# A change to a kernel

A Trainium2 kernel in raw Bass. Each change is traced through the code before it is run; then its result is given, and at the end why.

## The inputs

The reference program's inputs, by name, type and shape:

~~~text
L0_attn_hidden_states: float32 [4, 1024, 256]
L0_attn_cons_vec: float32 [16]
L0_attn_Wq: float32 [256, 256]
L0_attn_bq: float32 [256]
L0_attn_Wk: float32 [256, 256]
L0_attn_bk: float32 [256]
L0_attn_Wv: float32 [256, 256]
L0_attn_bv: float32 [256]
L0_attn_cg_W: float32 [256, 16]
L0_attn_cg_b: float32 [16]
L0_attn_am_W: float32 [16, 16]
L0_attn_am_b: float32 [16]
L0_attn_ca_Win: float32 [256, 768]
L0_attn_ca_bin: float32 [768]
L0_attn_ca_Wout: float32 [256, 256]
L0_attn_ca_bout: float32 [256]
L0_attn_mc_Win: float32 [256, 768]
L0_attn_mc_bin: float32 [768]
L0_attn_mc_Wout: float32 [256, 256]
L0_attn_mc_bout: float32 [256]
L0_attn_Wo: float32 [256, 256]
L0_attn_bo: float32 [256]
L0_ffn_router_w: float32 [256, 8]
L0_ffn_router_b: float32 [8]
L0_ffn_we_gate: float32 [8, 256, 256]
L0_ffn_we_up: float32 [8, 256, 256]
L0_ffn_we_down: float32 [8, 256, 256]
L1_attn_Wq: float32 [256, 256]
L1_attn_Wk: float32 [256, 256]
L1_attn_Wv: float32 [256, 256]
L1_attn_Wo: float32 [256, 256]
L1_attn_alpha_raw: float32 [1, 16, 1, 1]
L1_attn_beta_raw: float32 [1, 16, 1, 1]
L1_ffn_gate_w: float32 [16, 256]
L1_ffn_Wg: float32 [16, 1024, 256]
L1_ffn_Wu: float32 [16, 1024, 256]
L1_ffn_Wd: float32 [16, 256, 1024]
L1_ffn_Sg: float32 [512, 256]
L1_ffn_Su: float32 [512, 256]
L1_ffn_Sd: float32 [256, 512]
~~~

## The kernel

This version passes the check below. Parts that the changes do not touch are left out, as marked.

~~~python
import concourse.bass as bass
from concourse import mybir
from contextlib import ExitStack
F32 = mybir.dt.float32
BF16 = mybir.dt.bfloat16
I32 = mybir.dt.int32
ALU = mybir.AluOpType
ACT = mybir.ActivationFunctionType
AX = mybir.AxisListType
P = 128
B, T, D = 4, 1024, 256
N = B * T
KD = D // P
CH = 512
NCH = N // CH
TT = CH // P
H16, HD16 = 16, 16
H64, HD64 = 4, 64
CAUSAL_W = 0.7
META_W = (0.9 - 0.8) / 0.2 * 0.3
# ... lines 21 to 23 left out
class Steps:
    def __init__(self, sem, names, passed):
        self.passed = passed
        self.sem, self.names, self.n, self.at = sem, list(names), len(names), 0
        self.index = {x: k for k, x in enumerate(self.names)}
    def start(self, eng):
        eng.sem_inc(self.sem, self.n)
    def value(self, i, name, back=0):
        return (i + (1 - back)) * self.n + (self.index[name] + 1)
    def wait(self, eng, i, name, back=0, alone=False):
        eng.wait_ge(self.sem, self.value(i, name, back))
        if alone:
            apart(eng, self.passed)
    def done(self, ins, name):
        self.turn(name)
        return ins.then_inc(self.sem, 1)
# ... lines 40 to 45 left out
class Count:
    def __init__(self, sem):
        self.sem, self.base = sem, 0
    def wait(self, eng, value):
        eng.wait_ge(self.sem, self.base + value)
    def up(self, ins, by=1):
        return ins.then_inc(self.sem, by)
    def start(self, eng, by):
        eng.sem_inc(self.sem, by)
class Moves:
    def __init__(self, sem, n=1, credit=1):
        self.sem, self.n, self.credit = sem, n, credit
    def start(self, eng):
        eng.sem_inc(self.sem, 16 * self.n)
    def wait(self, eng, i, back=0):
        eng.wait_ge(self.sem, (i + (1 + self.credit - back)) * (16 * self.n))
# ... lines 62 to 81 stand in the diff
def column(v):
    return v.rearrange("(k p) -> p k", p=P)
# ... lines 84 to 87 left out
def load_all(eng, pairs, sem):
    for dst, src in pairs:
        eng.dma_start(dst, src, allow_slow_non_contiguous=True).then_inc(sem, 16)
    return 16 * len(pairs)
def fill_identity(nc, pool, ident, made, before=0):
    nc.gpsimd.memset(ident, 0.0).then_inc(made, 1)
    pool.wait_ge(made, before + 1)
    nc.gpsimd.affine_select(out=ident, in_=ident, compare_op=ALU.not_equal, fill=1.0, base=0,
                            pattern=[[-1, P]], channel_multiplier=1).then_inc(made, 1)
def split_exactly(nc, dve, steps, i, job, full, rest, parts):
    last = full
    for c, part in enumerate(parts):
        steps.done(nc.vector.tensor_copy(part, last), (*job, "part", c))
        if c + 1 < len(parts):
            steps.wait(dve, i, (*job, "part", c))
            steps.done(nc.vector.tensor_tensor(rest, last, part, ALU.subtract), (*job, "rest", c))
            steps.wait(dve, i, (*job, "rest", c))
            last = rest
def split_names(job, parts):
    names = []
    for c in range(parts):
        names.append((*job, "part", c))
        if c + 1 < parts:
            names.append((*job, "rest", c))
    return names
def project_hidden(nc, io, scr):
# ... lines 114 to 129 stand in the diff
        BANKS = 7
        bank = [st.ps(f"bank{i}", [P, CH]) for i in range(BANKS)]
        modps = st.ps("modps", [P, KD])
# ... lines 133 to 135 left out
        dve_names = []
        for job in jobs:
            dve_names += [job] * (job[1] not in on_act)
            dve_names += split_names(job, PARTS[job[1]]) if job[1] in PARTS else []
        mm = st.steps("mm", jobs)
        act_s = st.steps("act", [x for x in jobs if x[1] in on_act])
# ... lines 142 to 148 stand in the diff
        weights = [(w["q"][:], rows(io["L0_attn_Wq"])), (w["k"][:], rows(io["L0_attn_Wk"])), (w["mod"][:], rows(io["cg_W16"])),
                   (w["q2"][:], rows(ca)[:, :, 0:D]), (w["k2"][:], rows(ca)[:, :, D:2 * D]),
                   (wv[:, :, 0:D], rows(io["L0_attn_Wv"])), (wv[:, :, D:2 * D], rows(ca)[:, :, 2 * D:3 * D]),
# ... lines 152 to 159 left out
        def _(sp):
# ... lines 161 to 163 left out
            with sp.Fori(0, NCH // 2) as i:
                for j in range(2):
                    here = slice(j * CH, (j + 1) * CH)
                    for kind, n in PARTS.items():
                        for m in range(KD):
# ... lines 169 to 184 stand in the diff
            for m in range(KD):
                nc.tensor.matmul(modps[:, m:m + 1], am[:, m * P:(m + 1) * P], cons[:, :], start=True, stop=True)\
                    .then_inc(s_modps, 1)
            mm.start(pe)
            with pe.Fori(0, NCH // 2) as i:
                for n, job in enumerate(jobs):
# ... lines 191 to 193 left out
                    before, back = bank_before(jobs, BANKS, n)
                    emptied(before).wait(pe, i, before, back)
# ... lines 196 to 203 left out
        def _(act):
            act.wait_ge(s_modb, 2)
            act_s.start(act)
            with act.Fori(0, NCH // 2) as i:
                for n, job in enumerate(jobs):
                    j, kind, m = job
                    if kind not in on_act:
                        continue
                    mm.wait(act, i, job)
# ... lines 213 to 222 stand in the diff
        @block.vector
        def _(dve):
# ... lines 225 to 228 left out
            nc.vector.tensor_tensor(modb[:], modb[:], modps[:], ALU.add).then_inc(s_modb, 1)
            dve_s.start(dve)
# ... lines 231 to 237 stand in the diff
                    if kind == "q":
                        mm.wait(dve, i, job)
                        act_s.wait(dve, i, (j, "mod", m))
# ... lines 241 to 252 left out
        def _(pool):
            with pool.Fori(0, NCH // 2) as i:
                for j in range(2):
                    mm.wait(pool, i, (j, *LAST), back=1)
                    loaded[j].done(pool.dma_start(xT[j][:], rows(io["hT"])[:, :, bass.ts(i * 2 + j, CH)]))
def attention(nc, passed, counts, name, hd, q, k, parts_q, parts_k, v, out):
    SL, KT, HALF = 4, T // P, T // CH
    heads = N * D // T // hd
    GROUPS = heads // SL
    wide = hd == 64
    unit = 1 if wide else SL
    SHIFT = 64 if wide else 96
    NSH = 1 if wide else 2
    NLOAD = 7 if wide else 13
    SCALE = float(hd) ** -0.5
    with ExitStack() as ctx:
        st = Stage(nc, ctx, name, passed)
        dt = F32 if wide else BF16
        qs = [st.sb(f"q{s}", [SHIFT + NSH, T], dt) for s in range(SL)]
        ks = [st.sb(f"k{s}", [SHIFT + NSH, T], dt) for s in range(SL)]
# ... lines 273 to 275 left out
        VC = 96 if wide else 32
        vs = [st.sb(f"v{s}", [P, KT, VC]) for s in range(SL)]
        ident = st.sb("ident", [P, P], dt)
        probs = [st.sb(f"probs{s}", [P, T]) for s in range(4)]
        mx = st.sb("mx", [P, KT, HALF])
        mxr = st.sb("mxr", [P, KT])
        shift = [st.sb(f"shift{s}", [P, KT, NSH], dt) for s in range(2)]
        got = st.sb("got", [P, T])
        inv = st.sb("inv", [P, T])
        res = st.sb("res", [P, T])
        sc = [st.ps(f"scores{s}", [P, T]) for s in range(2)]
        sm = [st.ps(f"maxima{s}", [P, CH]) for s in range(HALF)]
        acc = st.ps("acc", [P, T])
        c = counts
        s_made, s_set, s_load = c["made"], c["set"], [c[f"load{s}"] for s in range(SL)]
        s_sm, s_red, s_fold, s_shift = c["maxima_scored"], c["reduced"], c["folded"], c["shift_ready"]
        s_mt, s_mtc = c["shift_turned"], c["shift_placed"]
        s_sc, s_exp, s_pv = c["scored"], c["exped"], c["values_done"]
        s_got, s_norm, s_nrm, s_st = c["got"], c["normed"], c["inverted"], c["stored"]
        block = st.block()
# ... lines 296 to 333 left out
            def store(g, j):
                u = g * (SL // unit) + j // unit
                s_norm.wait(sp, u + 2)
                if wide:
                    sp.dma_start(out[bass.ds(u * hd, hd), :], res[0:hd, :]).then_inc(s_st.sem, 16)
                else:
                    for x in range(SL):
                        for h in range(HALF):
                            at, cols = narrow_place(x, h)
                            sp.dma_start(out[bass.ds(u * (SL * hd) + x * hd, hd), h * CH:(h + 1) * CH], res[at:at + hd, cols]).then_inc(s_st.sem, 16)
# ... lines 344 to 381 left out
            def turn_shift(g, j):
                s_shift.wait(pe, g * SL + (j + 1))
                for h in range(HALF):
                    for t in range(KT // HALF):
                        last = nc.tensor.matmul(sm[h][SHIFT:SHIFT + NSH, t * P:(t + 1) * P],
                                                shift[j % 2][:, h * (KT // HALF) + t, :], ident[:], start=True, stop=True)
                    last.then_inc(s_mt.sem, 1)
# ... lines 389 to 430 left out
            def place_shift(g, j):
                s = j % SL
                for h in range(HALF):
                    s_mt.wait(act, g * (SL * HALF) + (j * HALF + h + 1))
                    nc.scalar.activation(qs[s][SHIFT:SHIFT + NSH, h * CH:(h + 1) * CH], sm[h][SHIFT:SHIFT + NSH, :],
                                         ACT.Copy).then_inc(s_mtc.sem, 1)
# ... lines 437 to 456 left out
        def _(dve):
# ... lines 458 to 461 left out
            PIECE = T // KT
# ... lines 463 to 512 left out
        def _(pool):
            fill_identity(nc, pool, ident[:], s_made.sem, s_made.base)
            s_norm.start(pool, 1)
            r = 64 if wide else P
            with pool.Fori(0, heads // unit) as u:
                s_nrm.wait(pool, u * (KT + 1) + (KT + 1))
                s_st.wait(pool, u * (16 * NST) + 16 * NST)
                nc.gpsimd.tensor_tensor(res[0:r, :], got[0:r, :], inv[0:r, :], ALU.mult).then_inc(s_norm.sem, 1)
        units = heads // unit
        added = {"made": 2, "set": 1, "maxima_scored": heads * KT * HALF, "reduced": heads * KT * HALF,
                 "folded": heads * (FOLD - 1), "shift_ready": heads, "shift_turned": heads * HALF, "shift_placed": heads * HALF,
                 "scored": heads * KT, "exped": heads * KT + EXP0, "values_done": heads * KT + PV0, "got": units + 1,
                 "normed": units + 1, "inverted": (KT + 1) * units, "stored": 16 * NST * (units + 1)}
        for x, n in added.items():
# ... lines 527 to 532 stand in the diff
    return {x: Count(ctx.enter_context(nc.semaphore("attention_" + x))) for x in names}
# ... lines 534 to 540 stand in the diff
        plain = [st.sb(f"plain{j}", [P, KD, CH]) for j in range(2)]
# ... lines 542 to 550 stand in the diff
        kinds = [(x, m) for x in ("mix", "q", "k") for m in range(KD)] + [("v", t) for t in range(TT)]
        jobs = [(j, *x) for j in range(2) for x in kinds]
# ... lines 553 to 566 stand in the diff
        weights = [(w["mix"][:], rows(io["L0_attn_ca_Wout"])), (w["q"][:], rows(win)[:, :, 0:D]), (w["k"][:], rows(win)[:, :, D:2 * D]),
                   (w["v"][:], rows(win)[:, :, 2 * D:3 * D]), (bias["mix"][:], column(io["L0_attn_ca_bout"])),
# ... lines 569 to 572 left out
        def _(sp):
# ... lines 574 to 576 left out
            with sp.Fori(0, B) as i:
                for j in range(2):
# ... lines 579 to 597 stand in the diff
                for j in range(2):
                    here = slice(j * CH, (j + 1) * CH)
                    dve_s.wait(pool, i, (j, "mix", KD - 1), back=1)
                    loaded[j].done(pool.dma_start(causal[j][:], rows(scr["ctx2"][bass.ds(i * D, D), here])))
                    loaded[j].done(pool.dma_start(plain[j][:], rows(scr["ctx1"][bass.ds(i * D, D), here])))
        @block.tensor
        def _(pe):
            pe.wait_ge(s_w, 16 * len(weights))
            mm.start(pe)
            with pe.Fori(0, B) as i:
                for n, job in enumerate(jobs):
# ... lines 609 to 613 left out
                    before, back = bank_before(jobs, BANKS, n)
# ... lines 615 to 624 left out
        def _(act):
            act.wait_ge(s_b, 1)
            act_s.start(act)
            with act.Fori(0, B) as i:
                for n, job in enumerate(jobs):
                    j, kind, m = job
                    if kind == "v":
                        continue
                    mm.wait(act, i, job)
                    if kind == "mix":
# ... lines 635 to 644 stand in the diff
            dve.wait_ge(s_w, 16 * len(weights))
            nc.vector.tensor_scalar(b_scaled[:], bias["mix"][:], CAUSAL_W, None, ALU.mult).then_inc(s_b, 1)
            dve_s.start(dve)
            with dve.Fori(0, B) as i:
                for n, job in enumerate(jobs):
                    j, kind, m = job
                    if kind == "mix":
                        act_s.wait(dve, i, job)
                        if m == 0:
                            loaded[j].wait(dve, i)
                            stored["mix"].wait(dve, 2 * i + j, back=1)
# ... lines 656 to 658 left out
                    elif kind == "v":
                        if m == 0:
# ... lines 661 to 671 stand in the diff
def norm_start(nc, dve, dve_s, i, j, y, stats, mv, var, tiles=TT, summed=True):
    for t in range(tiles):
# ... lines 674 to 676 left out
    for t in range(tiles):
        dve_s.wait(dve, i, (j, "stats", t), alone=True)
# ... lines 679 to 681 left out
def norm_end(nc, dve, dve_s, act_s, i, j, y, mv, std, inv, out, tiles=TT):
# ... lines 683 to 688 left out
def meta_output(nc, io, scr):
    with ExitStack() as ctx:
        st = Stage(nc, ctx, "close", scr["passed"])
        w = {x: st.sb("w_" + x, [P, KD, D]) for x in ("mix", "out")}
        b_mix, b_scaled, b_out = st.sb("b_mix", [P, KD]), st.sb("b_scaled", [P, KD]), st.sb("b_out", [P, D])
        ident = st.sb("ident", [P, P])
        plain = [st.sb(f"plain{j}", [P, KD, CH]) for j in range(2)]
        meta = [st.sb(f"meta{j}", [P, KD, CH]) for j in range(2)]
# ... lines 697 to 703 left out
        var, std, inv = st.sb("var", [P, TT]), st.sb("std", [P, TT]), st.sb("inv", [P, TT])
        BANKS = 8
        bank = [st.ps(f"bank{i}", [P, CH]) for i in range(BANKS)]
# ... lines 707 to 709 left out
        act_names, dve_names = [], []
# ... lines 711 to 713 left out
        act_s, dve_s = st.steps("act", act_names), st.steps("dve", dve_names)
        pool_s = st.steps("pool", [(j, t) for j in range(2) for t in range(TT)])
        taken = lambda job: (dve_s, (job[0], "summed", job[2])) if job[1] == "out" else (act_s, job)
        loaded = [st.moves(f"loaded{j}", 3, credit=0) for j in range(2)]
        stored, storedT = st.moves("stored"), st.moves("storedT")
        s_w, s_b, s_made = st.sem("weights"), st.sem("bias"), st.sem("made")
        block = st.block()
# ... lines 721 to 827 left out
def experts_top2(nc, io, scr):
    E = 8
    NONE = 3e38
    with ExitStack() as ctx:
        st = Stage(nc, ctx, "top2", scr["passed"])
        wg, wu, wd = (st.sb(n, [P, E, KD, D]) for n in ("wg", "wu", "wd"))
        wr, br = st.sb("wr", [P, KD, E]), st.sb("br", [P, E])
        first = st.sb("first", [P, E])
        ident = st.sb("ident", [P, P])
        xT = [st.sb(f"xT{j}", [P, KD, CH]) for j in range(2)]
        x = [st.sb(f"x{j}", [P, TT, D]) for j in range(2)]
        logit, eq, rank, sel1, sel2, rest = (st.sb(n, [P, TT, E]) for n in ("logit", "eq", "rank", "sel1", "sel2", "rest"))
# ... lines 840 to 846 left out
        var, std, inv = st.sb("var", [P, TT]), st.sb("std", [P, TT]), st.sb("inv", [P, TT])
        bank = [st.ps(f"bank{i}", [P, CH]) for i in range(8)]
# ... lines 849 to 859 left out
        act_names, dve_names = [], []
# ... lines 861 to 869 left out
        mm, act_s, dve_s = st.steps("mm", jobs), st.steps("act", act_names), st.steps("dve", dve_names)
# ... lines 871 to 879 left out
        loaded = [st.moves(f"loaded{j}", 2, credit=0) for j in range(2)]
        stored, storedT = st.moves("stored"), st.moves("storedT")
        s_w, s_made = st.sem("weights"), st.sem("made")
        block = st.block()
# ... lines 884 to 900 left out
        def _(pool):
            fill_identity(nc, pool, ident[:], s_made)
            nc.gpsimd.iota(first[:], pattern=[[-1, E]], base=E, channel_multiplier=0, allow_small_or_imprecise_dtypes=True).then_inc(s_made, 1)
            with pool.Fori(0, NCH // 2) as i:
                for j in range(2):
                    chunk = bass.ts(i * 2 + j, CH)
                    mm.wait(pool, i, (j, "g", E - 1, KD - 1), back=1)
                    mm.wait(pool, i, (j, "u", E - 1, KD - 1), back=1)
                    loaded[j].done(pool.dma_start(xT[j][:], rows(scr["x1T"])[:, :, chunk]))
                    dve_s.wait(pool, i, (j, "acc", 0, TT - 1), back=1)
                    loaded[j].done(pool.dma_start(x[j][:], scr["x1"][chunk, :].rearrange("(t p) n -> p t n", p=P)))
# ... lines 912 to 997 left out
                    step("rest", V.scalar_tensor_tensor(rest[:], sel1[:], -NONE, logit[:], ALU.mult, ALU.add))
# ... lines 999 to 1028 left out
HP = H16 // HH
# ... lines 1030 to 1036 left out
def memory_projections(nc, io, scr):
    with ExitStack() as ctx:
        st = Stage(nc, ctx, "mproj", scr["passed"])
        wq, wkv = st.sb("wq", [P, KD, D]), st.sb("wkv", [P, KD, 2 * D])
        ident = st.sb("ident", [P, P])
# ... lines 1042 to 1046 left out
        length2, length, bounded, inv = (st.sb(n, [P, TT * H16]) for n in ("length2", "length", "bounded", "inv"))
        A = st.sb("A", [P, HH, SUB, HP, SUB])
        S = st.sb("S", [P, HH, SUB, HP * HD16])
# ... lines 1050 to 1052 left out
        bank = [st.ps(f"bank{i}", [P, CH]) for i in range(8)]
# ... lines 1054 to 1070 left out
        dve_names = []
# ... lines 1072 to 1078 left out
        act_s, dve_s = st.steps("act", act_names), st.steps("dve", dve_names)
        pool_s = st.steps("pool", [("far", n) for n in range(len(far))] + [(x, i) for i in range(SUB - 1, 0, -1) for x in ("share", "rows")])
        PARTS = ((0, 0, HP), (1, 0, HP // 2), (1, HP // 2, HP))
        loaded = st.moves("loaded", credit=0)
        stored = {x: st.moves("stored_" + x, HH if x in ("v", "s") else 1) for x in ("q", "v", "kT", "s")}
        s_w, s_made, s_alpha = st.sem("weights"), st.sem("made"), st.sem("alpha")
        block = st.block()
# ... lines 1086 to 1123 left out
        by_token = lambda out, i: out[:, 0:HP * i * HD16].rearrange("p (h j e) -> p h j e", h=HP, e=HD16)
# ... lines 1125 to 1257 left out
    G = nc.gpsimd
    G.memset(blocks, 1.0).then_inc(made, 1)
    pool.wait_ge(made, before + 1)
    G.affine_select(out=blocks, in_=blocks, compare_op=ALU.is_ge, fill=0.0, base=0, pattern=[[-HD16, HP]], channel_multiplier=1).then_inc(made, 1)
    pool.wait_ge(made, before + 2)
    G.affine_select(out=blocks, in_=blocks, compare_op=ALU.is_ge, fill=0.0, base=HD16 - 1, pattern=[[HD16, HP]], channel_multiplier=-1).then_inc(made, 1)
def memory_steps(nc, io, scr):
    SPC = C64 // SUB
    W = 32
    with ExitStack() as ctx:
        st = Stage(nc, ctx, "steps", scr["passed"])
# ... lines 1269 to 1281 left out
        s_w, s_made, s_gate, s_zero = st.sem("raw"), st.sem("made"), st.sem("gates"), st.sem("zeroed")
        steps = [(j, u) for j in range(2) for u in range(SPC)]
        before = lambda j, u: (steps[steps.index((j, u)) - 1], (j, u) == (0, 0))
        mm = st.steps("mm", [(*s, x, h) for s in steps for x, h in (("Y", 0), ("N", 1), ("N", 0), ("Y", 1))])
        dve_names = []
# ... lines 1287 to 1289 left out
        dve_s = st.steps("dve", dve_names)
        pool_s = st.steps("pool", ["v0", "v1"])
        act_s = st.steps("act", ["kT0", "kT1"])
        ROWS, KEYS = 2 * B, HH
        loaded = [st.moves(f"loaded{j}", ROWS + KEYS) for j in range(2)]
        stored = [st.moves(f"stored{j}") for j in range(2)]
        block = st.block()
# ... lines 1297 to 1321 left out
        def _(pool):
            fill_blocks(nc, pool, blocks[:], s_made, 0)
            pool.wait_ge(s_gate, 3)
            nc.gpsimd.tensor_scalar(beta_row[:].rearrange("p (h d) -> p h d", d=HD16), beta[:].unsqueeze(2).broadcast_to([P, H16, HD16]),
                                    2.0, None, ALU.mult).then_inc(s_gate, 1)
            pool.wait_ge(s_gate, 4)
            pool_s.start(pool)
            with pool.Fori(0, NC64 // 2) as i:
                for j in range(2):
                    loaded[j].wait(pool, i)
                    pool_s.done(nc.gpsimd.tensor_tensor(v[j][:], v[j][:], beta_row[:].unsqueeze(1).broadcast_to([P, SPC, D]), ALU.mult), f"v{j}")
        @block.scalar
        def _(act):
            act.wait_ge(s_w, 32)
            nc.scalar.activation(gates[:], raw[:], ACT.Sigmoid).then_inc(s_gate, 1)
            nc.scalar.activation(beta[:], beta[:], ACT.Sigmoid).then_inc(s_gate, 1)
            act.wait_ge(s_gate, 3)
            act_s.start(act)
            with act.Fori(0, NC64 // 2) as i:
                for j in range(2):
                    loaded[j].wait(act, i)
                    for half in range(HH):
                        last = nc.scalar.mul(kT[j][:, half], kT[j][:, half], gates[:, half:half + 1])
                    act_s.done(last, f"kT{j}")
# ... lines 1346 to 1371 left out
        def _(dve):
            V = nc.vector
# ... lines 1374 to 1409 left out
def chunk_attention(nc, io, scr):
    J = 4
    MEM_W = 0.1
    SCALE = float(HD16) ** -0.5
    NEG = -3e38
    PAIRS = H16 // 2
    with ExitStack() as ctx:
        st = Stage(nc, ctx, "chunk", scr["passed"])
        wo = st.sb("wo", [P, KD, D])
        ident = st.sb("ident", [P, P])
        blocks = st.sb("blocks", [P, HP])
        blocksm = st.sb("blocksm", [P, HP])
        causal = st.sb("causal", [P, C64])
# ... lines 1423 to 1431 left out
        s1, s2, probs = (two(n, [P, H16, C64]) for n in ("s1", "s2", "probs"))
        normed = each("pnorm", [P, H16, C64])
        mx, sums, rec = (two(n, [P, H16]) for n in ("mx", "sums", "rec"))
# ... lines 1435 to 1439 left out
        var, std, inv = st.sb("var", [P, J]), st.sb("std", [P, J]), st.sb("inv", [P, J])
        scores = st.ps("scores", [P, H16, C64])
# ... lines 1442 to 1451 left out
        alone = lambda x: [(j, x) for j in range(J)]
        pe_order = order(["scores", "mem"], []) + order(["turn"], ["ctx", "out"]) + alone("newT")
        act_order = order(["mem"], ["probs"]) + order(["probsT"], ["ctxT"]) + [(0, "sqrt")] + alone("newT")
        first, later = ("s1", "mx", "s2"), ("sums", "rec", "normed")
        mm, act_s = st.steps("mm", pe_order), st.steps("act", act_order)
        dve_s = st.steps("dve", order(first, later) + [(0, "summed", j) for j in range(J)] + norm_names(0, J))
        pool_s = st.steps("pool", order(["kexp", "mexp"], []))
        NL = 5 + 4
        loaded = [st.moves(f"loaded{j}", NL, credit=1) for j in range(J)]
# ... lines 1461 to 1604 left out
        def _(dve):
            V = nc.vector
# ... lines 1607 to 1645 left out
NE = 16
FE = 4 * D
FS = 2 * D
CAP = N * 2 // NE
CT = CAP // P
NT = N // P
def shared_expert_and_choice(nc, io, scr):
    F = NT * NE
    VALS = 5
# ... lines 1655 to 2041 left out
def final_norm(nc, io, scr):
    with ExitStack() as ctx:
# ... lines 2044 to 2047 left out
        var, std, inv = st.sb("var", [P, TT]), st.sb("std", [P, TT]), st.sb("inv", [P, TT])
# ... lines 2049 to 2053 left out
        by_token = lambda a, i, j: a[bass.ts(2 * i + j, CH), :].rearrange("(t p) n -> p t n", p=P)
        @block.sync
        def _(sp):
            for s in loaded:
                s.start(sp)
            with sp.Fori(0, NCH // 2) as i:
                for j in range(2):
                    dve_s.wait(sp, i, (j, "normed", TT - 1), back=1)
                    loaded[j].done(sp.dma_start(y[j][:], by_token(scr["acc"], i, j)))
        @block.scalar
        def _(act):
# ... lines 2065 to 2067 left out
            with act.Fori(0, NCH // 2) as i:
                for j in range(2):
                    dve_s.wait(act, i, (j, "eps"))
                    act_s.done(nc.scalar.activation(std[:], var[:], ACT.Sqrt), (j, "sqrt"))
                    dve_s.wait(act, i, (j, "normed", TT - 1))
                    stored[j].done(act.dma_start(by_token(io["out"], i, j), new[j][:]))
            for s in stored:
                s.wait(act, NCH // 2 - 1)
        @block.vector
        def _(dve):
            dve_s.start(dve)
            with dve.Fori(0, NCH // 2) as i:
                for j in range(2):
                    loaded[j].wait(dve, i)
                    norm_start(nc, dve, dve_s, i, j, y[j], stats, mv, var, summed=False)
                    stored[j].wait(dve, i, back=1)
                    norm_end(nc, dve, dve_s, act_s, i, j, y[j], mv, std, inv, new[j])
def build(nc, io):
# ... lines 2086 to 2096 stand in the diff
    ctx = ExitStack()
    passed, counts = ctx.enter_context(nc.semaphore("passed")), attention_counts(nc, ctx)
# ... lines 2099 to 2107 stand in the diff
    memory_steps(nc, io, scr)
    chunk_attention(nc, io, scr)
# ... lines 2110 to 2140 left out
~~~

## The check

Each version is built for the chip and then run in the instruction-level simulator with its race detector on. The run must end, and the outputs must be finite and agree with the reference within bounds. A version can fail by a data race, a semaphore race, a deadlock, NaN or inf, wrong values, a read of memory that it has not written, or a refusal by the build. The simulator fills memory that was never written with NaN and refuses most reads of bytes that still belong to an earlier tile. The race detector takes semaphore waits and drains, with what follows from them, as order. Queue order serves between TensorE's matmuls and transposes, except in the row-tile case below; on another engine it does not order a compute instruction's write after an earlier compute instruction's read, whatever the distance. It also counts as data races, when nothing orders them, two engines on one PSUM bank and 32-partition quadrant, reads included; two matmuls from different row tiles of one tiling mode into one bank and quadrant; and two Pool instructions in which different Q7 cores both read or both write the same 16 partitions, the cores being counted from each operand's start partition. A wait on an engine's compute instruction covers its earlier compute instructions. Most reads of SBUF or PSUM bytes last written under another tensor's name are refused, padding included.

## Change 1, to the kernel above

~~~diff
--- before.py
+++ after.py
@@ -62,20 +62,33 @@
     def done(self, dma):
         return dma.then_inc(self.sem, 16)
 class Stage:
-    def __init__(self, nc, ctx, name, passed):
+    def __init__(self, nc, ctx, name, passed, cleared=False):
         self.nc, self.ctx, self.name = nc, ctx, name
-        self.passed = passed
+        self.passed, self.sems, self.cleared = passed, [], cleared
     def sb(self, name, shape, dt=F32):
         return self.ctx.enter_context(self.nc.sbuf_tensor(f"{self.name}_{name}", shape, dt))
     def ps(self, name, shape, dt=F32):
         return self.ctx.enter_context(self.nc.psum_tensor(f"{self.name}_{name}", shape, dt))
     def sem(self, name):
-        return self.ctx.enter_context(self.nc.semaphore(f"{self.name}_{name}"))
+        if not self.cleared:
+            return self.nc.alloc_semaphore(f"{self.name}_{name}")
+        sem = self.ctx.enter_context(self.nc.semaphore(f"{self.name}_{name}"))
+        self.sems.append(sem)
+        return sem
     def steps(self, name, names):
         return Steps(self.sem(name), names, self.passed)
     def moves(self, name, n=1, credit=1):
         return Moves(self.sem(name), n, credit)
+    def clear(self):
+        numbers = sorted(x.num for x in self.sems)
+        first = 0
+        for n in range(1, len(numbers) + 1):
+            if n == len(numbers) or numbers[n] != numbers[n - 1] + 1:
+                self.nc.gpsimd.sem_clear(range(numbers[first], numbers[n - 1] + 1))
+                first = n
     def block(self):
+        if self.cleared:
+            self.ctx.callback(self.clear)
         return self.ctx.enter_context(self.nc.Block())
 def rows(w):
     return w.rearrange("(k p) n -> p k n", p=P)
@@ -114,16 +127,18 @@
     with ExitStack() as ctx:
         st = Stage(nc, ctx, "proj", scr["passed"])
         T_KINDS = ("mod", "q", "k", "q2", "k2")
-        PARTS = {"q": 3, "k": 3, "q2": 2, "k2": 2}
+        PARTS = {"q": 3, "k": 3}
+        WHOLE = ("q2", "k2")
         w = {x: st.sb("w_" + x, [P, KD, D]) for x in T_KINDS}
         wv = st.sb("wv", [P, KD, 2 * D])
-        bias = {x: st.sb("b_" + x, [P, KD]) for x in PARTS}
+        bias = {x: st.sb("b_" + x, [P, KD]) for x in (*PARTS, *WHOLE)}
         bv = st.sb("bv", [P, 2 * D])
         am, cons = st.sb("am", [16, D]), st.sb("cons", [16, 1])
         cgb, amb, modb = st.sb("cgb", [P, KD]), st.sb("amb", [P, KD]), st.sb("modb", [P, KD])
         xT = [st.sb(f"xT{j}", [P, KD, CH]) for j in range(2)]
         mod = st.sb("mod", [P, KD, CH])
         full = {x: st.sb(x + "_full", [P, KD, CH]) for x in PARTS}
+        whole = {x: [st.sb(f"{x}_whole{j}", [P, KD, CH]) for j in range(2)] for x in WHOLE}
         part = {x: st.sb(x + "_part", [P, KD, n, CH], BF16) for x, n in PARTS.items()}
         rest = st.sb("rest", [P, CH])
         v = st.sb("v", [P, TT, 2 * D])
@@ -142,7 +157,8 @@
         dve_s = st.steps("dve", dve_names)
         emptied = lambda job: act_s if job[1] in on_act else dve_s
         loaded = [st.moves(f"loaded{j}", credit=0) for j in range(2)]
-        stored = {x: st.moves(f"stored_{x}", n) for x, n in {"q": KD, "k": KD, "q2": KD + 1, "k2": KD + 1, "v": 2 * TT}.items()}
+        stored = {x: st.moves(f"stored_{x}", n) for x, n in {"q": KD, "k": KD, "v": 2 * TT}.items()}
+        stored |= {(x, j): st.moves(f"stored_{x}{j}") for x in WHOLE for j in range(2)}
         s_w, s_modps, s_modb = st.sem("weights"), st.sem("modps"), st.sem("modb")
         block = st.block()
         ca, cab = io["L0_attn_ca_Win"], io["L0_attn_ca_bin"]
@@ -169,16 +185,17 @@
                             dve_s.wait(sp, i, split_names((j, kind, m), n)[-1])
                             stored[kind].done(sp.dma_start(
                                 scr[kind + "_part"][:, bass.ds(i * D + m * P, P), here].rearrange("c p n -> p c n"), part[kind][:, m]))
-                        if n == 2:
-                            stored[kind].done(sp.dma_start(rows(scr[kind][bass.ds(i * D, D), here]), full[kind][:]))
+                    for kind in WHOLE:
+                        act_s.wait(sp, i, (j, kind, KD - 1), alone=True)
+                        stored[kind, j].done(sp.dma_start(rows(scr[kind][bass.ds(i * D, D), here]), whole[kind][j][:]))
                     dve_s.wait(sp, i, (j, *LAST))
                     for t in range(TT):
-                        for dst, cols in ((scr["v"], slice(0, D)), (scr["v2"], slice(D, 2 * D))):
-                            stored["v"].done(sp.dma_start(
-                                dst[bass.ds(i * 4, 4), j * CH + t * P:j * CH + (t + 1) * P, :].rearrange("g p c -> p g c"),
-                                v[:, t, cols].rearrange("p (g c) -> p g c", c=64)))
-            for s in stored.values():
-                s.wait(sp, NCH - 1)
+                        stored["v"].done(sp.dma_start(
+                            scr["v"][bass.ds(i * 4, 4), j * CH + t * P:j * CH + (t + 1) * P, :].rearrange("g p c -> p g c"),
+                            v[:, t, 0:D].rearrange("p (g c) -> p g c", c=64)))
+                        stored["v"].done(sp.dma_start(scr["v2"][bass.ds(i * T + j * CH + t * P, P), :], v[:, t, D:2 * D]))
+            for x, s in stored.items():
+                s.wait(sp, NCH - 1 if x in (*PARTS, "v") else NCH // 2 - 1)
         @block.tensor
         def _(pe):
             pe.wait_ge(s_w, 16 * len(weights))
@@ -213,10 +230,13 @@
                     if kind == "mod":
                         dve_s.wait(act, i, (1 - j, "q", m), back=1 - j)
                         ins = nc.scalar.activation(mod[:, m, :], bank[n % BANKS][:], ACT.Sigmoid, bias=modb[:, m:m + 1])
+                    elif kind in WHOLE:
+                        if m == 0:
+                            stored[kind, j].wait(act, i, back=1)
+                        ins = nc.scalar.activation(whole[kind][j][:, m, :], bank[n % BANKS][:], ACT.Identity,
+                                                   bias=bias[kind][:, m:m + 1])
                     else:
                         dve_s.wait(act, i, split_names((1 - j, kind, m), PARTS[kind])[-1], back=1 - j)
-                        if kind != "k" and m == 0:
-                            stored[kind].wait(act, 2 * i + j, back=1)
                         ins = nc.scalar.activation(full[kind][:, m, :], bank[n % BANKS][:], ACT.Identity,
                                                    bias=bias[kind][:, m:m + 1])
                     act_s.done(ins, job)
@@ -231,7 +251,7 @@
             with dve.Fori(0, NCH // 2) as i:
                 for n, job in enumerate(jobs):
                     j, kind, m = job
-                    if kind == "mod":
+                    if kind == "mod" or kind in WHOLE:
                         continue
                     if m == 0:
                         stored[kind].wait(dve, 2 * i + j, back=1)
@@ -527,6 +547,233 @@
             counts[x].base += n
         for x in s_load:
             x.base += 16 * NLOAD * GROUPS
+def pair_attention(nc, scr, name, q, k, v, out):
+    PAIRS, KT, HALF = B * 2, T // P, 2
+    HALVES = PAIRS * HALF
+    UNITS = HALVES * KT
+    AHEAD = 12
+    SCALE = HD64 ** -0.5
+    heads = ((0, slice(0, 64)), (1, slice(64, 128)))
+    with ExitStack() as ctx:
+        st = Stage(nc, ctx, name, scr["passed"], cleared=True)
+        SLOTS = 3
+        qs = [st.sb(f"q{s}", [P, T]) for s in range(SLOTS)]
+        ks = [st.sb(f"k{s}", [P, T]) for s in range(SLOTS)]
+        vs = [st.sb(f"v{s}", [P, KT, P]) for s in range(SLOTS)]
+        ident = st.sb("ident", [P, P], BF16)
+        ones, ones16 = st.sb("ones", [P, 64]), st.sb("ones16", [P, P], BF16)
+        NPROBS = 4
+        probs = [st.sb(f"probs{s}", [P, 2, CH]) for s in range(NPROBS)]
+        mx = [st.sb(f"mx{s}", [P, TT, 2, 2]) for s in range(2)]
+        least = [st.sb(f"least{s}", [P, TT, 2]) for s in range(2)]
+        shift = [st.sb(f"shift{s}", [P, TT, P], BF16) for s in range(2)]
+        shiftT = [st.sb(f"shiftT{s}", [P, CH], BF16) for s in range(2)]
+        total = [st.sb(f"total{s}", [P, 2, CH]) for s in range(2)]
+        got, sums, inv = st.sb("got", [P, CH]), st.sb("sums", [P, CH]), st.sb("inv", [P, CH])
+        res = [st.sb(f"res{s}", [P, CH]) for s in range(2)]
+        sm = st.ps("maxima", [P, 2, CH])
+        sc = [st.ps(f"scores{s}", [P, 2, CH]) for s in range(2)]
+        acc, aux = st.ps("acc", [P, CH]), st.ps("aux", [P, CH])
+        s_made, s_set = st.sem("made"), st.sem("set")
+        s_load = [st.sem(f"load{s}") for s in range(SLOTS)]
+        s_max, s_red, s_low, s_shift = st.sem("maxima_scored"), st.sem("reduced"), st.sem("lowest"), st.sem("shift_ready")
+        s_turn, s_placed = st.sem("shift_turned"), st.sem("shift_placed")
+        s_sc, s_exp, s_val = st.sem("scored"), st.sem("exped"), st.sem("values_done")
+        s_add, s_tot, s_sum = st.sem("probs_added"), st.sem("totalled"), st.sem("sums_out")
+        s_got, s_inv, s_res, s_st = st.sem("acc_out"), st.sem("inverted"), st.sem("normed"), [st.sem(f"stored{s}") for s in range(2)]
+        block = st.block()
+        NL = 3
+        PIECES = 4
+        unit = lambda u: (u // 16, u // KT, u // KT % HALF, u % KT)
+        def loaded(eng, p):
+            eng.wait_ge(s_load[p % SLOTS], (p // SLOTS + 1) * 16 * NL)
+        def store(sp, g):
+            sp.wait_ge(s_res, g + 1)
+            sp.dma_start(out[g // 2 * P:(g // 2 + 1) * P, g % 2 * CH:(g % 2 + 1) * CH], res[g % 2][:]).then_inc(s_st[g % 2], 16)
+        @block.sync
+        def _(sp):
+            for p in range(PAIRS):
+                s, r = p % SLOTS, slice(p * P, (p + 1) * P)
+                if p >= SLOTS:
+                    sp.wait_ge(s_val, (p - SLOTS + 1) * 16)
+                sp.dma_start(qs[s][:], q[r, :]).then_inc(s_load[s], 16)
+                sp.dma_start(ks[s][:], k[r, :]).then_inc(s_load[s], 16)
+                sp.dma_start(vs[s][:], v[p // 2 * T:(p // 2 + 1) * T, p % 2 * P:(p % 2 + 1) * P].rearrange("(t p) c -> p t c", p=P)).then_inc(s_load[s], 16)
+                if p >= SLOTS:
+                    for g in (2 * (p - SLOTS), 2 * (p - SLOTS) + 1):
+                        store(sp, g)
+            for g in range(2 * (PAIRS - SLOTS), HALVES):
+                store(sp, g)
+            for s in s_st:
+                sp.wait_ge(s, 16 * (HALVES // 2))
+        @block.tensor
+        def _(pe):
+            def maxima(m):
+                p, g, h, x = unit(m)
+                s, t, half = p % SLOTS, h * TT + x // 2, x % 2
+                if m % 16 == 0:
+                    loaded(pe, p)
+                if m:
+                    pe.wait_ge(s_red, m)
+                for a, r in heads:
+                    last = nc.tensor.matmul(sm[:, a, :], qs[s][r, t * P:(t + 1) * P], ks[s][r, half * CH:(half + 1) * CH], start=True, stop=True)
+                last.then_inc(s_max, 1)
+            def turn_shift(g):
+                pe.wait_ge(s_shift, g + 1)
+                if g >= 1:
+                    pe.wait_ge(s_placed, g)
+                if g >= 2:
+                    pe.wait_ge(s_sum, g - 1)
+                for t in range(TT):
+                    last = nc.tensor.matmul(aux[:, t * P:(t + 1) * P], shift[g % 2][:, t, :], ident[:], start=True, stop=True)
+                last.then_inc(s_turn, 1)
+            def scores(u):
+                p, g, h, t = unit(u)
+                s, cols = p % SLOTS, slice(h * CH, (h + 1) * CH)
+                if u >= 2:
+                    pe.wait_ge(s_exp, u - 1)
+                for a, r in heads:
+                    nc.tensor.matmul(sc[u % 2][:, a, :], ks[s][r, t * P:(t + 1) * P], qs[s][r, cols], start=True, stop=False)
+                if t == 0:
+                    pe.wait_ge(s_placed, g + 1)
+                for a, r in heads:
+                    last = nc.tensor.matmul(sc[u % 2][:, a, :], ones16[r, :], shiftT[g % 2][r, :], start=False, stop=True)
+                last.then_inc(s_sc, 1)
+            def values(u):
+                p, g, h, t = unit(u)
+                pe.wait_ge(s_exp, u + 1)
+                if t == 0 and g:
+                    pe.wait_ge(s_got, g)
+                for a, r in heads:
+                    last = nc.tensor.matmul(acc[r, :], vs[p % SLOTS][:, t, r], probs[u % NPROBS][:, a, :], start=(t == 0), stop=(t == KT - 1))
+                last.then_inc(s_val, 1)
+            def sum_keys(g):
+                pe.wait_ge(s_add, (g + 1) * (KT - 1))
+                pe.wait_ge(s_placed, min(g + 2, HALVES))
+                if g:
+                    pe.wait_ge(s_sum, g)
+                for a, r in heads:
+                    last = nc.tensor.matmul(aux[r, :], ones[:], total[g % 2][:, a, :], start=True, stop=True)
+                last.then_inc(s_tot, 1)
+            pe.wait_ge(s_made, 2)
+            pe.wait_ge(s_set, 1)
+            for m in range(AHEAD):
+                maxima(m)
+                if m == 9:
+                    turn_shift(0)
+            for u in range(UNITS):
+                g, t = u // KT, u % KT
+                scores(u)
+                if u + AHEAD < UNITS:
+                    maxima(u + AHEAD)
+                if u:
+                    values(u - 1)
+                if t == 2 and g:
+                    sum_keys(g - 1)
+                if t == 5 and g + 1 < HALVES:
+                    turn_shift(g + 1)
+            values(UNITS - 1)
+            sum_keys(HALVES - 1)
+        @block.scalar
+        def _(act):
+            def place_shift(g):
+                act.wait_ge(s_turn, g + 1)
+                if g >= 2:
+                    act.wait_ge(s_sc, (g - 1) * KT)
+                nc.scalar.activation(shiftT[g % 2][:], aux[:], ACT.Copy).then_inc(s_placed, 1)
+            def sums_out(g):
+                act.wait_ge(s_tot, g + 1)
+                if g:
+                    act.wait_ge(s_inv, g * PIECES)
+                nc.scalar.activation(sums[:], aux[:], ACT.Copy).then_inc(s_sum, 1)
+            def acc_out(g):
+                act.wait_ge(s_val, (g + 1) * KT)
+                if g:
+                    act.wait_ge(s_res, g)
+                nc.scalar.activation(got[:], acc[:], ACT.Copy).then_inc(s_got, 1)
+            place_shift(0)
+            for u in range(UNITS):
+                g, t = u // KT, u % KT
+                act.wait_ge(s_sc, u + 1)
+                if u >= NPROBS:
+                    act.wait_ge(s_val, u - NPROBS + 1)
+                    before = u - NPROBS
+                    act.wait_ge(s_add, before // KT * (KT - 1) + max(before % KT, 1))
+                nc.scalar.activation(probs[u % NPROBS][:], sc[u % 2][:], ACT.Exp, scale=SCALE).then_inc(s_exp, 1)
+                if t == 0 and g:
+                    acc_out(g - 1)
+                if t == 2 and g:
+                    sums_out(g - 1)
+                if t == 5 and g + 1 < HALVES:
+                    place_shift(g + 1)
+            acc_out(HALVES - 1)
+            sums_out(HALVES - 1)
+        @block.vector
+        def _(dve):
+            V = nc.vector
+            for s in range(2):
+                V.memset(shift[s][:], 0.0)
+            V.memset(ones[:], 1.0)
+            V.memset(ones16[:], 1.0).then_inc(s_set, 1)
+            dve.wait_ge(s_set, 1)
+            def reduce(m):
+                g, x = m // KT, m % KT
+                dve.wait_ge(s_max, m + 1)
+                V.tensor_reduce(mx[g % 2][:, x // 2, :, x % 2], sm[:], AX.X, ALU.max).then_inc(s_red, 1)
+            def make_shift(g):
+                dve.wait_ge(s_red, (g + 1) * KT)
+                if g >= 2:
+                    dve.wait_ge(s_turn, g - 1)
+                to = shift[g % 2][:].rearrange("p t (a c) -> p t a c", a=2)
+                V.tensor_reduce(to[:, :, :, 0], mx[g % 2][:], AX.X, ALU.max, negate=True)
+                V.tensor_reduce(least[g % 2][:], mx[g % 2][:], AX.X, ALU.max, negate=True).then_inc(s_low, 1)
+                dve.wait_ge(s_low, g + 1)
+                V.tensor_tensor(to[:, :, :, 1], least[g % 2][:], to[:, :, :, 0], ALU.subtract).then_inc(s_shift, 1)
+            def invert(g, piece):
+                if piece == 0:
+                    dve.wait_ge(s_sum, g + 1)
+                    if g:
+                        dve.wait_ge(s_res, g)
+                cols = slice(piece * P, (piece + 1) * P)
+                V.reciprocal(inv[:, cols], sums[:, cols]).then_inc(s_inv, 1)
+            for m in range(AHEAD):
+                reduce(m)
+                if m % KT == KT - 1:
+                    make_shift(m // KT)
+            for u in range(UNITS):
+                g, t = u // KT, u % KT
+                m = u + AHEAD
+                if m < UNITS:
+                    reduce(m)
+                    if m % KT == KT - 1:
+                        make_shift(m // KT)
+                if t >= 3 and t < 3 + PIECES and g:
+                    invert(g - 1, t - 3)
+            for piece in range(PIECES):
+                invert(HALVES - 1, piece)
+        @block.gpsimd
+        def _(pool):
+            G = nc.gpsimd
+            fill_identity(nc, pool, ident[:], s_made)
+            def norm(g):
+                pool.wait_ge(s_inv, (g + 1) * PIECES)
+                pool.wait_ge(s_got, g + 1)
+                if g >= 2:
+                    pool.wait_ge(s_st[g % 2], 16 * (g // 2))
+                G.tensor_tensor(res[g % 2][:], got[:], inv[:], ALU.mult).then_inc(s_res, 1)
+            for u in range(UNITS):
+                g, t = u // KT, u % KT
+                pool.wait_ge(s_exp, u + 1)
+                if t == 1:
+                    if g >= 2:
+                        pool.wait_ge(s_tot, g - 1)
+                    G.tensor_tensor(total[g % 2][:], probs[(u - 1) % NPROBS][:], probs[u % NPROBS][:], ALU.add).then_inc(s_add, 1)
+                elif t:
+                    pool.wait_ge(s_add, g * (KT - 1) + t - 1)
+                    G.tensor_tensor(total[g % 2][:], total[g % 2][:], probs[u % NPROBS][:], ALU.add).then_inc(s_add, 1)
+                if t == KT - 1 and g:
+                    norm(g - 1)
+            norm(HALVES - 1)
 def attention_counts(nc, ctx):
     names = ("made", "set", "load0", "load1", "load2", "load3", "maxima_scored", "reduced", "folded", "shift_ready", "shift_turned",
              "shift_placed", "scored", "exped", "values_done", "got", "normed", "inverted", "stored")
@@ -534,7 +781,7 @@
 def mix_and_project(nc, io, scr):
     with ExitStack() as ctx:
         st = Stage(nc, ctx, "mix", scr["passed"])
-        PARTS = {"q": 2, "k": 2}
+        WHOLE = ("q", "k")
         w = {x: st.sb("w_" + x, [P, KD, D]) for x in ("mix", "q", "k", "v")}
         bias = {x: st.sb("b_" + x, [P, KD]) for x in ("mix", "q", "k")}
         bv, b_scaled = st.sb("bv", [P, D]), st.sb("b_scaled", [P, KD])
@@ -542,9 +789,7 @@
         causal = [st.sb(f"causal{j}", [P, KD, CH]) for j in range(2)]
         share = st.sb("share", [P, KD, CH])
         mixed = [st.sb(f"mixed{j}", [P, KD, CH]) for j in range(2)]
-        full = {x: st.sb(x + "_full", [P, KD, CH]) for x in PARTS}
-        part = {x: st.sb(x + "_part", [P, KD, 2, CH], BF16) for x in PARTS}
-        rest = st.sb("rest", [P, CH])
+        whole = {x: [st.sb(f"{x}_whole{j}", [P, KD, CH]) for j in range(2)] for x in WHOLE}
         v = st.sb("v", [P, TT, D])
         BANKS = 8
         bank = [st.ps(f"bank{i}", [P, CH]) for i in range(BANKS)]
@@ -553,14 +798,13 @@
         dve_names = []
         for j, kind, m in jobs:
             dve_names += [(j, kind, m)] * (kind in ("mix", "v"))
-            dve_names += split_names((j, kind, m), 2) if kind in PARTS else []
         mm = st.steps("mm", jobs)
         act_s = st.steps("act", [x for x in jobs if x[1] != "v"])
         dve_s = st.steps("dve", dve_names)
         emptied = lambda job: dve_s if job[1] == "v" else act_s
         loaded = [st.moves(f"loaded{j}", 2, credit=0) for j in range(2)]
-        stored = {"q": st.moves("stored_q", KD + 1), "k": st.moves("stored_k", KD + 1), "v": st.moves("stored_v", TT),
-                  "mix": st.moves("stored_mix", 1)}
+        stored = {"v": st.moves("stored_v"), "mix": st.moves("stored_mix", 1)}
+        stored |= {(x, j): st.moves(f"stored_{x}{j}") for x in WHOLE for j in range(2)}
         s_w, s_b = st.sem("weights"), st.sem("bias")
         block = st.block()
         win, bin_ = io["L0_attn_mc_Win"], io["L0_attn_mc_bin"]
@@ -579,19 +823,13 @@
                     here = slice(j * CH, (j + 1) * CH)
                     dve_s.wait(sp, i, (j, "mix", KD - 1), alone=True)
                     stored["mix"].done(sp.dma_start(rows(scr["mixed"][bass.ds(i * D, D), here]), mixed[j][:]))
-                    for kind in PARTS:
-                        for m in range(KD):
-                            dve_s.wait(sp, i, split_names((j, kind, m), 2)[-1], alone=True)
-                            stored[kind].done(sp.dma_start(
-                                scr[kind + "3_part"][:, bass.ds(i * D + m * P, P), here].rearrange("c p n -> p c n"), part[kind][:, m]))
-                        stored[kind].done(sp.dma_start(rows(scr[kind + "3"][bass.ds(i * D, D), here]), full[kind][:]))
+                    for kind in WHOLE:
+                        act_s.wait(sp, i, (j, kind, KD - 1), alone=True)
+                        stored[kind, j].done(sp.dma_start(rows(scr[kind + "3"][bass.ds(i * D, D), here]), whole[kind][j][:]))
                     dve_s.wait(sp, i, (j, *LAST), alone=True)
-                    for t in range(TT):
-                        stored["v"].done(sp.dma_start(
-                            scr["v3"][bass.ds(i * 4, 4), j * CH + t * P:j * CH + (t + 1) * P, :].rearrange("g p c -> p g c"),
-                            v[:, t, :].rearrange("p (g c) -> p g c", c=64)))
-            for s in stored.values():
-                s.wait(sp, NCH - 1)
+                    stored["v"].done(sp.dma_start(scr["v3"][bass.ds(i * T + j * CH, CH), :].rearrange("(t p) n -> p t n", p=P), v[:]))
+            for x, s in stored.items():
+                s.wait(sp, NCH - 1 if x in ("v", "mix") else NCH // 2 - 1)
         @block.gpsimd
         def _(pool):
             with pool.Fori(0, B) as i:
@@ -635,10 +873,9 @@
                         dve_s.wait(act, i, (1 - j, "mix", m), back=1 - j)
                         ins = nc.scalar.activation(share[:, m, :], bank[n % BANKS][:], ACT.Identity, bias=b_scaled[:, m:m + 1], scale=CAUSAL_W)
                     else:
-                        dve_s.wait(act, i, split_names((1 - j, kind, m), 2)[-1], back=1 - j)
                         if m == 0:
-                            stored[kind].wait(act, 2 * i + j, back=1)
-                        ins = nc.scalar.activation(full[kind][:, m, :], bank[n % BANKS][:], ACT.Identity, bias=bias[kind][:, m:m + 1])
+                            stored[kind, j].wait(act, i, back=1)
+                        ins = nc.scalar.activation(whole[kind][j][:, m, :], bank[n % BANKS][:], ACT.Identity, bias=bias[kind][:, m:m + 1])
                     act_s.done(ins, job)
         @block.vector
         def _(dve):
@@ -661,11 +898,6 @@
                             stored["v"].wait(dve, 2 * i + j, back=1)
                         mm.wait(dve, i, job)
                         dve_s.done(nc.vector.tensor_tensor(v[:, m, :], bank[n % BANKS][:, 0:D], bv[:], ALU.add), job)
-                    else:
-                        if m == 0:
-                            stored[kind].wait(dve, 2 * i + j, back=1)
-                        act_s.wait(dve, i, job)
-                        split_exactly(nc, dve, dve_s, i, job, full[kind][:, m, :], rest[:], [part[kind][:, m, c, :] for c in range(2)])
 def norm_names(j, tiles=TT):
     return [(j, "stats", t) for t in range(tiles)] + [(j, "aggr", t) for t in range(tiles)] + [(j, "eps"), (j, "inverse")]\
         + [(j, "normed", t) for t in range(tiles)]
@@ -2086,11 +2318,11 @@
     def d(name, shape, dt=F32):
         return nc.dram_tensor("scratch_" + name, shape, dt, kind="Internal").ap()
     by_head, by_feature, by_token, values = (B * D, T), (D, N), (N, D), (B * H64, T, HD64)
-    scr = {n + "_part": d(n + "_part", (c, *by_head), BF16) for n, c in (("q", 3), ("k", 3), ("q2", 2), ("k2", 2), ("q3", 2), ("k3", 2))}
+    scr = {n + "_part": d(n + "_part", (c, *by_head), BF16) for n, c in (("q", 3), ("k", 3))}
     scr |= {n: d(n, by_head) for n in ("q2", "k2", "q3", "k3", "ctx1", "ctx2", "ctx3", "mixed")}
-    scr |= {n: d(n, values) for n in ("v", "v2", "v3")}
+    scr |= {"v": d("v", values)}
     scr |= {n: d(n, by_feature) for n in ("x1T", "x2T", "x3T", "q4T")}
-    scr |= {n: d(n, by_token) for n in ("x1", "x2", "x3", "v4", "s4", "acc")}
+    scr |= {n: d(n, by_token) for n in ("x1", "x2", "x3", "v2", "v3", "v4", "s4", "acc")}
     scr |= {n: d(n, by_feature) for n in ("kT",)}
     scr |= {"M": d("M", (NC64, P, B * HH * HD16))}
     scr |= {"idx": d("idx", (P, NE, CT), I32), "wts": d("wts", (P, NE, CT))}
@@ -2099,9 +2331,9 @@
     scr["passed"] = passed
     project_hidden(nc, io, scr)
     attention(nc, passed, counts, "modulated", HD16, None, None, scr["q_part"], scr["k_part"], scr["v"], scr["ctx1"])
-    attention(nc, passed, counts, "causal", HD64, scr["q2"], scr["k2"], scr["q2_part"], scr["k2_part"], scr["v2"], scr["ctx2"])
+    pair_attention(nc, scr, "causal", scr["q2"], scr["k2"], scr["v2"], scr["ctx2"])
     mix_and_project(nc, io, scr)
-    attention(nc, passed, counts, "meta", HD64, scr["q3"], scr["k3"], scr["q3_part"], scr["k3_part"], scr["v3"], scr["ctx3"])
+    pair_attention(nc, scr, "meta", scr["q3"], scr["k3"], scr["v3"], scr["ctx3"])
     meta_output(nc, io, scr)
     experts_top2(nc, io, scr)
     memory_projections(nc, io, scr)
~~~

### Trace

1. The hunks in order.
 - `Stage`: a `cleared` flag. Uncleared stages use `nc.alloc_semaphore`; cleared ones collect semaphores, and `clear` issues a Pool `sem_clear` per run of numbers.
 - `project_hidden`: q2/k2 leave `PARTS` for `WHOLE`, with buffers `whole[x][j]`, semaphores `stored[x, j]`, new SP stores, v2 stored by token, and changed ACT and DVE branches.
 - `pair_attention`: new, 22 semaphores, 8 PSUM banks, unrolled.
 - `mix_and_project`: q/k become whole, v stored by one DMA.
 - `build`: scratch shapes, and two calls replaced.

2. Clearing. `self.ctx.callback(self.clear)` is pushed before the Block is entered, so on exit the Block closes first, then the clear is issued, then the numbers are released. Can the clear meet a last wait? Only if Block's end does not join the engines, and every stage here hands its DRAM results over across that end. Can the following stage's SP increment reach a number before Pool clears it? That depends on which numbers the allocator gives next, which no printed line shows. The old code released numbers uncleared between stages and still passed, which speaks against immediate reuse. This stays a residual risk.

3. `project_hidden` counts. `stored[kind, j].wait(act, i, back=1)` asks for (i+1)*16: 16 at i=0, the start credit; 32 at i=1, after one store; 64 at i=3. The final wait with i=3 asks 80 = 16 + 4*16. For q, k and v, NCH-1 = 7 gives 9*16*n = start + 8 trips; v issues 2*TT = 8 DMAs per trip, as its n says. The start loop lies in lines 161 to 163, left out. The store waits for ACT's (j, kind, 1), which covers m=0. Banks of q2/k2 are emptied through `act_s`, unless `on_act` in the left-out lines says otherwise; the old ACT branch already handled them. DVE skips them, and `dve_names` drops their split names with `PARTS`, so the count per trip agrees.

4. `mix_and_project`. The store `v[:]` to 512 rows at i*T + j*CH is one DMA with n=1; the last wait is 9*16 = 144 = 16 + 8*16. The DVE wait at 2i+j, back=1 is (2i+j+1)*16. Removing the DVE split removes the only reader of `full`, and its waits go with it; `whole` is read by SP alone. This closes.

5. Layout. q2 rows p*128 hold batch p//2, features (p%2)*128. v2 is (N, D), read at rows p//2*T and columns p%2*P. In `values`, `vs[:, t, r]` [128,64] by `probs[:, a, :]` fills `acc[r, :]`. Output rows g//2*P and columns g%2*CH match. `aux[r,:]` from `ones` gives key sums repeated on 64 rows. The shift: element 0 is bf16(-max), element 1 the residual, the other columns zero by memset. `turn_shift` yields shiftT[c, query]; ones16 over 64 rows sums hi + lo. Values are right.

6. PSUM. maxima 2 + scores 4 + acc 1 + aux 1 = 8 banks. Do different row tiles share a bank? `sm[:, a, :]` and `sc[..][:, a, :]` give head a its own bank, and the ones16 matmul uses the same rows r. acc and aux take K=128 operands, writing different quadrants per head, so `start=True` of one head leaves the other's bits, as the Trainium skill's PSUM page measures. This closes.

7. aux sharing. `turn_shift(1)` at u=5 waits s_placed 1. `sum_keys(0)` at u=10 waits s_add 7 and s_placed 2. `turn_shift(2)` at u=13 waits s_placed 2 and s_sum 1, met by `sums_out(0)` at ACT u=10. Last: `sum_keys(15)` waits s_placed 16 and s_sum 15. Every PE write follows the ACT read.

8. probs ring. exp(4) waits s_val 1 and s_add 1, the add that reads probs 0 and 1. exp(12): before=8, s_add 7+1 = 8, the t=1 add of group 1. exp(11): before=7, s_add 7. Pool adds 7 per group, so counts agree. total[0] at g=2 waits s_tot 1. Each accumulation waits for the previous add.

9. DVE on its own data. mx[0] is rewritten from m=16: its readers in `make_shift(0)` are covered by DVE's wait `s_low >= 1`. least[0] at g=2 is rewritten after s_turn 1, which follows s_shift 1, the reader's increment. to[..., 0] is covered likewise. Memsets precede `dve.wait_ge(s_set, 1)`. inv at g waits s_res g; sums wait s_inv 4g; got waits s_res g. Bf16 output of a max reduction: does a precision check refuse it? Max does not accumulate rounding, but the builder's check is not printed; a small risk.

10. Deadlock, prologue. PE issues maxima 0..9, then `turn_shift(0)` needs s_shift 1, made after reduce(7). DVE reaches reduce(11). `place_shift(0)` is ACT's first act; scores(0) passes after it. At u=8: scores(8), exp(8) needs s_val 5, then `acc_out(0)` needs s_val 8 from values(7), which PE issues in trip 8. values(8) in trip 9 waits s_got 1, supplied.

11. Deadlock, middle. DVE `invert(0,0)` at u=11 needs s_sum 1 from ACT u=10, which needs PE trip 10; PE has then issued maxima(22), needing s_red 22, and reduce(21) comes before the invert. maxima(24) at u=12 needs reduce(23), issued in DVE trip 11 before its invert. Pool norm(0) at u=15 needs s_inv 4, from DVE trip 14, whose reduce(26) needs PE trip 14. ACT acc_out(1) at u=16 needs s_res 1. No cycle.

12. Loads. p=3 waits s_val 16, which covers all PE reads of pair 0; it is needed at m=48, trip 36. Next, SP waits s_res 2 (norm(1), trip 23), before p=4's load, needed at trip 52. res[g%2] waits 16*(g//2), with one store in flight per semaphore, as the DMA page of the Trainium skill asks. At the end each s_st holds 8*16 = 128.

13. Operands. Pool touches only SBUF; fp32 matmuls pair with fp32 and bf16 with bf16; the SBUF sum is near 75 KiB. The semaphore total cannot be formed from the printed lines.

14. No fault follows from a printed line. The riskiest new access is aux alternating between turned shifts and key sums, closed by `pe.wait_ge(s_placed, min(g + 2, HALVES))` with `pe.wait_ge(s_sum, g - 1)`. The remaining doubt is the clear against reused semaphores. The forecast is a pass.

Verdict before the run: it passes the check (chance of passing: 74 in 100).

### Result

The version passed the check. It also gave the right result on a Trainium2 chip.

## Why change 1 passed

A near version failed with a semaphore race:

~~~text
SemaphoreRace: Pool (I-5911) waits for semaphore $155 causal_stored >= 16, which can be met by SP (I-3027) (incremented it to 16) and also by SP (I-3029) (incremented it to 32): on hardware the wait may pass after either.
~~~

From that version to this one (the hunks that bear on the fault; 4 others are left out):

~~~diff
--- before.py
+++ after.py
@@ -568,5 +581,5 @@
         s_sc, s_exp, s_val = st.sem("scored"), st.sem("exped"), st.sem("values_done")
         s_add, s_tot, s_sum = st.sem("probs_added"), st.sem("totalled"), st.sem("sums_out")
-        s_got, s_inv, s_res, s_st = st.sem("acc_out"), st.sem("inverted"), st.sem("normed"), st.sem("stored")
+        s_got, s_inv, s_res, s_st = st.sem("acc_out"), st.sem("inverted"), st.sem("normed"), [st.sem(f"stored{s}") for s in range(2)]
         block = st.block()
         NL = 3
@@ -577,5 +590,5 @@
         def store(sp, g):
             sp.wait_ge(s_res, g + 1)
-            sp.dma_start(out[g // 2 * P:(g // 2 + 1) * P, g % 2 * CH:(g % 2 + 1) * CH], res[g % 2][:]).then_inc(s_st, 16)
+            sp.dma_start(out[g // 2 * P:(g // 2 + 1) * P, g % 2 * CH:(g % 2 + 1) * CH], res[g % 2][:]).then_inc(s_st[g % 2], 16)
         @block.sync
         def _(sp):
@@ -592,5 +605,6 @@
             for g in range(2 * (PAIRS - SLOTS), HALVES):
                 store(sp, g)
-            sp.wait_ge(s_st, 16 * HALVES)
+            for s in s_st:
+                sp.wait_ge(s, 16 * (HALVES // 2))
         @block.tensor
         def _(pe):
@@ -746,5 +760,5 @@
                 pool.wait_ge(s_got, g + 1)
                 if g >= 2:
-                    pool.wait_ge(s_st, 16 * (g - 1))
+                    pool.wait_ge(s_st[g % 2], 16 * (g // 2))
                 G.tensor_tensor(res[g % 2][:], got[:], inv[:], ALU.mult).then_inc(s_res, 1)
             for u in range(UNITS):
~~~

The easiest place to break is the reuse of `res[g % 2]`. Pool may overwrite it only once the store issued two halves earlier has landed.

The rule comes from the message and the Trainium skill's DMA page: a DMA raises its semaphore from up to 16 engines that finish independently, so two DMAs in flight must not share a count when a wait that asks for less than their total can be met by either.

In the near version every store raised one `s_st`, and Pool waited `16 * (g - 1)`. At g=2 that is 16. `store(sp, 1)` waits only for `s_res` 2, not for store 0 to land, so either store can bring `causal_stored` to 16. The message says this of the increments to 16 and 32; these are likely stores 0 and 1. A pass of that wait on a count that includes some of store 1's increments could let Pool overwrite `res[0]` while store 0 still reads it.

Here `.then_inc(s_st[g % 2], 16)` splits the count, and norm waits `pool.wait_ge(s_st[g % 2], 16 * (g // 2))`: 16 at g=2 and g=3, 112 at g=15. Store g+2 needs `s_res` g+3, whose norm has already waited for store g. Each semaphore therefore has one store in flight, and the last wait is 16 * 8 = 128. Four other hunks also differ and are not printed; by the diff's heading they do not bear on the fault.

The trace in hindsight. The forecast was right. Step 12 decided it: `res[g%2] waits 16*(g//2), with one store in flight per semaphore`. It asserts the single flight without deriving it from `s_res`, and step 14 places the main risk at `aux` instead.

Step 4 is false in `removes the only reader of full`: the old code had two readers, the DVE `split_exactly` and the SP store `full[kind][:]`. Both are removed, so the finding stands.

The other recounted values hold: 22 semaphores, 80, 144, the add counts 7 and 8, 128, and about 74.94 KiB against "near 75".

Step 2 rested on a guess about number reuse, step 3 on the left-out `on_act` and start lines, and step 9 on an unprinted precision check. The pass settles those doubts for this build.

To carry over. When a double-buffered tile is stored by DMA, check whether two stores can be in flight on one semaphore at the reuse wait. Derive the single flight per semaphore from the wait chain that gates the next store.
